# A change to a kernel

A Trainium2 kernel in raw Bass. Each change is traced through the code before it is run; then its result is given, and at the end why.

## The inputs

From the reference program:

~~~python
kernel_name = 'mk_early_fusion_embed_d2_tok_img512_r4_c29094'
~~~

The reference program's inputs, by name, type and shape:

~~~text
x: float32 [32, 3, 224, 224]
x_txt: int32 [32, 77]
L0_tok_conv_w: float32 [768, 128]
L0_tok_conv_b: float32 [128]
L0_tok_cls_token: float32 [1, 1, 128]
L0_tok_pos_embed: float32 [1, 197, 128]
L0_tok_ln1_w: float32 [4, 128]
L0_tok_ln1_b: float32 [4, 128]
L0_tok_qkv_w: float32 [4, 128, 384]
L0_tok_qkv_b: float32 [4, 384]
L0_tok_proj_w: float32 [4, 128, 128]
L0_tok_proj_b: float32 [4, 128]
L0_tok_ln2_w: float32 [4, 128]
L0_tok_ln2_b: float32 [4, 128]
L0_tok_fc1_w: float32 [4, 128, 256]
L0_tok_fc1_b: float32 [4, 256]
L0_tok_fc2_w: float32 [4, 256, 128]
L0_tok_fc2_b: float32 [4, 128]
L0_tok_norm_w: float32 [128]
L0_tok_norm_b: float32 [128]
L0_txt_word2sememe: float32 [8000, 512]
L0_txt_W: float32 [512, 128]
L0_attn_w_qkv: float32 [384, 128]
L0_attn_w_agg: float32 [128, 128]
L0_attn_b_agg: float32 [128]
L0_ffn_ln_in_g: float32 [128]
L0_ffn_ln_in_b: float32 [128]
L0_ffn_router_w: float32 [128, 16]
L0_ffn_router_b: float32 [16]
L0_ffn_ew1: float32 [16, 128, 512]
L0_ffn_eb1: float32 [16, 512]
L0_ffn_ew2: float32 [16, 512, 128]
L0_ffn_eb2: float32 [16, 128]
L0_ffn_sw1: float32 [128, 256]
L0_ffn_sb1: float32 [256]
L0_ffn_sw2: float32 [256, 128]
L0_ffn_sb2: float32 [128]
L0_ffn_ff_ln_g: float32 [128]
L0_ffn_ff_ln_b: float32 [128]
L0_ffn_ff_w1: float32 [128, 512]
L0_ffn_ff_b1: float32 [512]
L0_ffn_ff_w2: float32 [512, 128]
L0_ffn_ff_b2: float32 [128]
L1_attn_W_qkv: float32 [128, 384]
L1_attn_b_qkv: float32 [384]
L1_attn_W_out: float32 [128, 128]
L1_attn_b_out: float32 [128]
L1_attn_W_gate: float32 [128, 128]
L1_attn_b_gate: float32 [128]
L1_attn_pos_bias: float32 [43, 8]
L1_attn_scale_embed: float32 [43, 16]
L1_attn_if_gain: float32 [8]
L1_attn_disp_amp: float32 [8]
L1_ffn_Wg: float32 [128, 8]
L1_ffn_W1: float32 [8, 128, 256]
L1_ffn_b1: float32 [8, 256]
L1_ffn_W2: float32 [8, 256, 128]
L1_ffn_b2: float32 [8, 128]
~~~

## The kernel

This version passes the check below. Parts that the changes do not touch are left out, as marked.

~~~python
import math
from contextlib import ExitStack
import concourse.bass as bass
from concourse import mybir
F32 = mybir.dt.float32
BF16 = mybir.dt.bfloat16
I32 = mybir.dt.int32
ACT = mybir.ActivationFunctionType
ALU = mybir.AluOpType
AX = mybir.AxisListType
P = 128
BATCH = 32
HEADS, HD = 8, 16
SLOT = 32
EPS = 1e-5
# ... lines 16 to 32 left out
def rsqrt(e, linked, v, y, s):
    linked(e.tensor_scalar(y.bitcast(I32), v.bitcast(I32), -0.5, RSQRT_MAGIC, ALU.mult, ALU.add))
    for _ in range(3):
        linked(e.tensor_tensor(s, y, y, ALU.mult))
        linked(e.scalar_tensor_tensor(s, s, -0.5, v, ALU.mult, ALU.mult))
        linked(e.scalar_tensor_tensor(y, s, 1.5, y, ALU.add, ALU.mult))
def chain(e, sig):
    count = [0]
    def linked(ins):
        count[0] += 1
        ins.then_inc(sig, 1)
        e.wait_ge(sig, count[0])
    return linked, count
def attention_phase(nc, tag, H, tokens, group, layers, w, ident, identb, mask_in):
    geo = Geometry(tokens)
    T, nt = tokens, geo.tiles
    G, rounds = group, BATCH // group
    N = layers * rounds
    mlp = "fc1" in w
    wide = nt * T <= 512
    jobs = [(h, list(range(nt))) for h in range(HEADS)] if wide else \
        [(h, [t]) for h in range(HEADS) for t in range(nt)]
    Jb = len(jobs)
    J = G * Jb
# ... lines 57 to 78 stand in the diff
                tick[j + PV_LAG].append(("pv", j // Jb, j))
            for g in range(G):
                end = (g + 1) * Jb + PV_LAG
                tick[end - 1].append(("os", g, 0))
                tick[end + 1].append(("o", g, 0))
                tick[end + 4].append(("oT", g, 0))
# ... lines 85 to 96 stand in the diff
    needs = {"yT": 1, "qk": 2, "v": 1, "m": 1, "o": 2, "oT": 1, "proj": 1, "y2T": 1, "fc1": 2, "fc2": 1}
    with ExitStack() as ctx:
        sems = Semaphores(nc, ctx)
        def sb(name, shape, dt=F32):
            return ctx.enter_context(nc.sbuf_tensor(f"{tag}_{name}", shape, dt))
        def signal(name):
            return sems.take(f"{tag}_{name}")
# ... lines 104 to 107 left out
        rowp = sb("rowp", [P, 2, P])
        Wp = sb("Wp", [P, 2, P])
        if mlp:
            W1 = sb("W1", [P, 2, 2 * P])
            W2 = sb("W2", [P, 2, 2, P])
# ... lines 113 to 118 stand in the diff
        rest = sb("rest", [P, G, 2, T])
        parts = sb("parts", [P, G, 2, 3, T], BF16)
        Mx = sb("Mx", [P, G, nt, HEADS])
        Mr = sb("Mr", [P, G, nt, HEADS])
        Mp = sb("Mp", [P, G, nt, 3, HEADS], BF16)
        MT = sb("MT", [3 * HEADS, G, T], BF16)
        QS = sb("QS", [P, 2, G, HEADS, T], BF16)
        KS = sb("KS", [P, 2, G, HEADS, T], BF16)
        VA = sb("VA", [P, 2, G, nt, HEADS, SLOT])
        PR = sb("PR", [P, SLOTS, JW])
        OS = sb("OS", [P, 2, T])
        RD = sb("RD", [P, 2, nt, 4])
# ... lines 131 to 151 stand in the diff
        qk_ready = signal("qk_ready")
        split1 = signal("split1")
        split2 = signal("split2")
        split3 = signal("split3")
        parts_ready = signal("parts_ready")
        spilled = [signal(f"spilled{g}") for g in range(G)]
        stacked = [signal(f"stacked{g}") for g in range(G)]
# ... lines 159 to 177 left out
        weights_in = signal("weights_in")
        numbers = range(gready[0].num, weights_in.num + 1)
        ready = sems.take(f"{tag}_ready")
        def group_of(r):
            return H[:, bass.ds(r * G, G), :, :]
        def weight_loads(to, stages, layers_of):
            def one(name, stage):
                return w[name][bass.ds(layers_of[stage], 1)]
            loads = []
            if "A" in stages:
                loads += [(Wqk[:, to, :], one("qkv", "A")[:, :, 0:2 * P].rearrange("o a b -> (o a) b")),
                          (Wv[:, to, :], one("qkv", "A")[:, :, 2 * P:3 * P].rearrange("o a b -> (o a) b")),
                          (bvm[:, to, :, :], one("bvm", "A").rearrange("o p t c -> (o p) t c")),
                          (colsA[:, to, :], one("cols", "A").rearrange("o a b -> (o a) b")),
                          (rowp[:, to, :], one("rows", "A")[:, 0, :].to_broadcast([P, P]))]
            if "B" in stages:
                loads += [(Wp[:, to, :], one("proj", "B").rearrange("o a b -> (o a) b"))]
            if "C" in stages:
                loads += [(W1[:, to, :], one("fc1", "C").rearrange("o a b -> (o a) b")),
                          (W2[:, to, :, :], one("fc2", "C").rearrange("o (c a) b -> (o a) c b", a=P)),
# ... lines 198 to 215 stand in the diff
                for b in range(2):
# ... lines 217 to 224 stand in the diff
                    use[ev, g, i] = (uses % 2, uses // 2)
                    uses += 1
            qb = 1 - q
            scores = [x for x in order if x[0] in ("s", "st")]
            suse = {(ev, j): (u % 4, u // 4) for u, (ev, g, j) in enumerate(scores)}
# ... lines 230 to 251 stand in the diff
                            e.dma_start(QS[96 + p:97 + p, q, g, :, :], MT[p * HEADS:(p + 1) * HEADS, g, :])\
                                .then_inc(m_stacked, 16)
                if "A" in stages:
                    e.wait_ge(m_stacked, 48 * G)
                if loads:
                    e.wait_ge(weights_in, 16 * len(loads))
# ... lines 258 to 262 left out
            def filled(e, key):
                b, k = use[key]
                e.wait_ge(gready[b], k + 1)
                return GB[b], gfree[b]
            @block.tensor
# ... lines 268 to 275 stand in the diff
                        mm.then_inc(done, 1)
                    if ev == "qk":
                        e.wait_ge(yT_ready, g + 1)
                        for x in range(2):
                            bank, done = bank_of(e, (ev, g, x))
                            e.matmul(bank[:, 0:T], Wqk[:, q, x * P:(x + 1) * P], yT[:, g, :],
                                     start=True, stop=True).then_inc(done, 1)
                    if ev == "v":
                        bank, done = bank_of(e, (ev, g, 0))
                        for t in range(nt):
                            mm = e.matmul(bank[:, t * P:(t + 1) * P], yT[:, g, geo.start[t]:geo.start[t] + P],
                                          Wv[:, q, :], start=True, stop=True)
# ... lines 288 to 295 stand in the diff
                        for i, t in enumerate(ts):
                            mm = e.matmul(SB[b][:, i * T:(i + 1) * T],
                                          QS[0:96, q, g, h, geo.start[t]:geo.start[t] + P],
                                          KS[0:96, q, g, h, :], start=True, stop=True)
                        mm.then_inc(sready[b], 1)
                    if ev == "st":
                        h, ts = jobs[j % Jb]
# ... lines 303 to 305 left out
                        for i, t in enumerate(ts):
                            mm = e.matmul(SB[b][:, i * T:(i + 1) * T],
                                          KS[0:99, qb, g, h, geo.start[t]:geo.start[t] + P],
                                          QS[0:99, qb, g, h, :], start=True, stop=True)
# ... lines 310 to 318 left out
                    if ev == "pv":
                        h, ts = jobs[j % Jb]
                        if j % Jb == 0 and g > 0:
                            e.wait_ge(os_ready, g)
                        e.wait_ge(p_ready, j + 1)
                        for i, t in enumerate(ts):
# ... lines 325 to 348 left out
                            mm = e.matmul(bank[:, t * P:(t + 1) * P], OT[:, g, t, :], Wp[:, q, :],
                                          start=True, stop=True)
                        mm.then_inc(done, 1)
                    if ev == "fc1":
# ... lines 353 to 359 stand in the diff
                        bank, done = bank_of(e, (ev, g, 0))
                        for t in range(nt):
                            for x in range(2):
                                mm = e.matmul(bank[:, t * P:(t + 1) * P],
# ... lines 364 to 367 left out
            def _(e):
                def turned(g, ev, dst, cols, wcol, bcol, ready):
                    bank, free = filled(e, (ev, g, 0))
                    for t in range(nt):
                        o = geo.own[t]
                        a = e.activation(dst[:, geo.start[t] + o:geo.start[t] + P],
                                         bank[:, t * P + o:(t + 1) * P], ACT.Identity,
                                         scale=cols[:, wcol:wcol + 1], bias=cols[:, bcol:bcol + 1])
                    a.then_inc(ready, 1)
                    e.wait_ge(ready, g + 1)
                    e.sem_inc(free, 1)
                for ev, g, j in order:
# ... lines 380 to 386 stand in the diff
                            e.activation(qk32[:, g, x, :], bank[:, 0:T], ACT.Identity,
                                         bias=colsA[:, q, x:x + 1]).then_inc(free, 1)
                        e.wait_ge(gfree[use[ev, g, 1][0]], use[ev, g, 1][1] + 1)
                        e.sem_inc(qk_ready, 1)
                    if ev == "st":
# ... lines 392 to 395 left out
                        e.activation(PR[:, j % SLOTS, :], SB[b][:, 0:JW], ACT.Exp, scale=HD ** -0.5)\
# ... lines 397 to 399 left out
                    if ev == "os":
                        e.wait_ge(pv_done, (g + 1) * Jb)
# ... lines 402 to 412 left out
                    if ev == "fc1":
                        if g > 1:
                            b, k = use["fc2", g - 2, 0]
                            e.wait_ge(gready[b], k + 1)
                        for x in range(2):
                            bank, free = filled(e, (ev, g, x))
                            e.activation(hid[:, g % 2, x, :], bank[:, 0:T], ACT.Gelu,
# ... lines 420 to 425 stand in the diff
                    hA = group_of(groups["A"])
                if "C" in stages:
                    hC = group_of(groups["C"])
                for ev, g, j in order:
                    if ev == "qk":
# ... lines 431 to 433 left out
                        for x in range(2):
                            e.wait_ge(split1, 2 * g + 1 + x)
                            e.tensor_tensor(rest[:, g, x, :], qk32[:, g, x, :], parts[:, g, x, 2 * x, :],
                                            ALU.subtract).then_inc(split2, 1)
# ... lines 438 to 444 stand in the diff
                    if ev == "y2T":
                        e.wait_ge(z2_ready, g + 1)
                        e.tensor_tensor(hC[:, g, :, :], hC[:, g, :, :],
                                        rowf[:, q:q + 1, :].to_broadcast([P, nt, P]), ALU.add)\
                            .then_inc(h2_biased, 1)
                if "A" in stages:
                    e.wait_ge(h_biased, G)
            @block.vector
# ... lines 453 to 486 stand in the diff
                            e.tensor_tensor(parts[:, g, x, 2 - 2 * x, :], rest[:, g, x, :], parts[:, g, x, 1, :],
                                            ALU.subtract).then_inc(parts_ready, 1)
                    if ev == "v":
                        bank, free = filled(e, (ev, g, 0))
                        for t in range(nt):
                            ins = e.scalar_tensor_tensor(
                                VA[:, q, g, t, :, 0:HD],
                                bank[:, t * P:(t + 1) * P].rearrange("p (h d) -> p h d", d=HD),
                                mask[:, t:t + 1], bvm[:, q, t, :].rearrange("p (h d) -> p h d", d=HD),
                                ALU.mult, ALU.add)
                        ins.then_inc(free, 1)
                    if ev == "s":
                        h, ts = jobs[j % Jb]
# ... lines 500 to 504 left out
                        if j % Jb == Jb - 1:
                            e.wait_ge(sfree[b], k + 1)
                            linked(e.tensor_copy(Mp[:, g, :, 0, :], Mx[:, g, :, :]))
                            linked(e.tensor_tensor(Mr[:, g, :, :], Mx[:, g, :, :], Mp[:, g, :, 0, :], ALU.subtract))
                            linked(e.tensor_copy(Mp[:, g, :, 1, :], Mr[:, g, :, :]))
                            e.tensor_tensor(Mp[:, g, :, 2, :], Mr[:, g, :, :], Mp[:, g, :, 1, :],
                                            ALU.subtract).then_inc(mp_ready, 1)
# ... lines 512 to 521 left out
                    if ev == "o":
                        for x in range(2):
                            bank, free = filled(e, (ev, g, x))
                            o4 = bank[:, 0:nt * P].rearrange("p (t h s) -> p t h s", t=nt, s=SLOT)
                            linked(e.reciprocal(RD[:, x, :, :], o4[:, :, :, HD]))
                            e.tensor_tensor(
                                ON[:, g, :, x * 64:(x + 1) * 64].rearrange("p t (h d) -> p t h d", d=HD),
                                o4[:, :, :, 0:HD], RD[:, x, :, :].unsqueeze(3).to_broadcast([P, nt, 4, HD]),
                                ALU.mult).then_inc(free, 1)
# ... lines 531 to 533 left out
                    if ev == "proj":
                        bank, free = filled(e, (ev, g, 0))
                        e.tensor_tensor(hs["B"][:, g, :, :], bank[:, 0:nt * P].rearrange("p (t c) -> p t c", c=P),
                                        hs["B"][:, g, :, :], ALU.add).then_inc(free, 1)
                    if ev == "fc2":
                        e.wait_ge(h2_biased, g + 1)
                        bank, free = filled(e, (ev, g, 0))
# ... lines 541 to 555 stand in the diff
                stages = "ABC" if mlp else "AB"
                round_at(i * 2 + p, stages, p, stages)
        for n in (N, N + 1):
            if in_flight(n):
                round_at(n - 2, in_flight(n), n % 2, in_flight(n + 1))
        sems.finish()
def ffn_phase(nc, tag, src, dst, cfg, w, ident):
# ... lines 563 to 567 left out
    NCH = sum(n for _, n in units)
    tokens = src.shape[0]
    GT = 4
# ... lines 571 to 573 left out
    with ExitStack() as ctx:
        sems = Semaphores(nc, ctx)
        def sb(name, shape, dt=F32):
            return ctx.enter_context(nc.sbuf_tensor(f"{tag}_{name}", shape, dt))
        def signal(name):
            return sems.take(f"{tag}_{name}")
        W1 = sb("W1", [P, NCH * P])
# ... lines 581 to 592 left out
        X = sb("X", [P, full * GT + 1, P])
        Y = sb("Y", [P, GT, P])
        Z = sb("Z", [P, GT, P])
        yT = sb("yT", [P, GT * P])
# ... lines 597 to 610 left out
        st6 = sb("st6", [P, GT, 6])
        mv = sb("mv", [P, GT, 2])
        var = sb("var", [P, GT])
        rs = sb("rs", [P, GT])
        tmp = sb("tmp", [P, GT])
        banks = [ctx.enter_context(nc.psum_tensor(f"{tag}_ps{i}", [P, 512], F32)) for i in range(8)]
        HB, YB, GB = banks[0:4], banks[4:6], banks[6]
        first = signal("first")
        z_ready = signal("z_ready")
        gready = signal("gready")
        gfree = signal("gfree")
        yT_ready = signal("yT_ready")
# ... lines 623 to 633 left out
        numbers = range(first.num, own.num + 1)
        loaded = sems.take(f"{tag}_loaded")
        stored = sems.take(f"{tag}_stored")
        loads = [(X[:, 0:full * GT, :], src[0:full * GT * P, :].rearrange("(t p) c -> p t c", p=P)),
                 (X[0:left, full * GT, :], src[full * GT * P:tokens, :]),
                 (W1[:, :], w["w1"]), (W2[:, :, :], w["w2"].rearrange("(k p) c -> p k c", p=P)),
# ... lines 640 to 642 left out
        if ffc:
            loads += [(F1[:, :], w["f1"]), (F2[:, :, :], w["f2"].rearrange("(k p) c -> p k c", p=P)),
                      (FB1[:, :], w["fb1"]), (FB2[:, :], w["fb2"].to_broadcast([P, P]))]
        with nc.Block() as block:
            @block.sync
            def _(e):
                for to, fr in loads:
                    e.dma_start(to, fr).then_inc(loaded, 16)
                e.wait_ge(loaded, 16 * len(loads))
# ... lines 652 to 655 left out
        def one_round(block, r, nt, rows):
            N = (nt - 1) * P + rows
            steps = []
            for u in range(len(units)):
                steps.append(("up", u))
                if u:
                    steps.append(("down", u - 1))
            steps.append(("down", len(units) - 1))
            hb_count = {}
            k = 0
            for u, (_, n) in enumerate(units):
# ... lines 667 to 677 left out
            def _(e):
# ... lines 679 to 683 left out
                def turn(count):
                    e.wait_ge(z_ready, count)
                    general()
                    for t in range(nt):
                        mm = e.transpose(GB[:, t * P:t * P + rows], Z[0:rows, t, :], ident[0:rows, 0:rows])
                    mm.then_inc(gready, 1)
                def up(u):
                    w1 = W1 if u < U else F1
                    at, n = chunk_list(u)
                    for c in range(n):
# ... lines 694 to 696 left out
                        e.matmul(HB[k % 4][:, 0:N], w1[:, (at + c) * P:(at + c + 1) * P], yT[:, 0:N],
                                 start=True, stop=True).then_inc(h_filled, 1)
                def down(u):
                    w2 = W2 if u < U else F2
                    at, n = chunk_list(u)
                    e.wait_ge(h_ready, hb_count[u] + n)
                    e.wait_ge(y_added, u)
                    for t in range(nt):
                        for c in range(n):
                            mm = e.matmul(YB[u % 2][0:rows, t * P:(t + 1) * P],
                                          hid[:, u % 2, c, t * P:t * P + rows], w2[:, at + c, :],
# ... lines 708 to 710 left out
                e.wait_ge(yT_ready, 1)
                general()
                for t in range(nt):
                    mm = e.matmul(GB[0:rows, t * E:(t + 1) * E], yT[:, t * P:t * P + rows], WR[:, :],
                                  start=True, stop=True)
                mm.then_inc(gready, 1)
                for n, (what, u) in enumerate(steps):
# ... lines 718 to 731 left out
                if ffc:
                    turn(2)
                    e.wait_ge(yT_ready, 2)
# ... lines 735 to 737 left out
            def _(e):
                def turned(count, use, c0):
                    e.wait_ge(gready, use)
                    if count == 2:
                        e.wait_ge(h_filled, hb_count[U])
                    if inner or count == 2:
                        ins = e.activation(yT[:, 0:N], GB[:, 0:N], ACT.Identity,
                                           scale=col[:, c0:c0 + 1], bias=col[:, c0 + 1:c0 + 2])
                    else:
                        ins = e.activation(yT[:, 0:N], GB[:, 0:N], ACT.Identity)
                    ins.then_inc(yT_ready, 1)
                    e.wait_ge(yT_ready, count)
                    e.sem_inc(gfree, 1)
                def hidden(u):
                    b1 = B1 if u < U else FB1
                    at, n = chunk_list(u)
                    if u > 1:
                        e.wait_ge(y_filled, u - 1)
                    for c in range(n):
                        k = hb_count[u] + c
                        e.wait_ge(h_filled, k + 1)
                        e.activation(hid[:, u % 2, c, 0:N], HB[k % 4][:, 0:N], act,
                                     bias=b1[:, at + c:at + c + 1]).then_inc(h_ready, 1)
                turned(1, 1, 0)
                e.wait_ge(lg_ready, 1)
                e.activation(pe_[0:rows, 0:nt, :], lg[0:rows, 0:nt, :], ACT.Exp,
# ... lines 764 to 766 left out
                e.activation(combT[:, 0:N], GB[0:K, 0:N], ACT.Identity).then_inc(cT_ready, 1)
# ... lines 768 to 771 left out
                if ffc:
                    turned(2, 5, 2)
                    hidden(U)
            @block.gpsimd
            def _(e):
                if inner:
                    e.wait_ge(z_ready, 1)
                    e.tensor_tensor(out[0:rows, 0:nt, :], x_of(), Y[0:rows, 0:nt, :], ALU.add)\
                        .then_inc(x_ready, 1)
                    e.wait_ge(x_ready, 1)
                    e.tensor_tensor(out[0:rows, 0:nt, :], out[0:rows, 0:nt, :],
                                    FB2[0:rows, :].unsqueeze(1).to_broadcast([rows, nt, P]), ALU.add)\
                        .then_inc(x_ready, 1)
            @block.vector
            def _(e):
                linked, _n = chain(e, own)
                def norm(x, y):
                    for t in range(nt):
                        ins = e.bn_stats(st6[0:rows, t, :], x[:, t, :])
                    linked(ins)
                    for t in range(nt):
                        ins = e.bn_aggr(mv[0:rows, t, :], st6[0:rows, t, :])
                    linked(ins)
                    linked(e.tensor_scalar(var[0:rows, 0:nt], mv[0:rows, 0:nt, 1], EPS, None, ALU.add))
                    rsqrt(e, linked, var[0:rows, 0:nt], rs[0:rows, 0:nt], tmp[0:rows, 0:nt])
                    for t in range(nt):
                        ins = e.tensor_scalar(y[0:rows, t, :], x[:, t, :], mv[0:rows, t, 0:1],
                                              rs[0:rows, t:t + 1], ALU.subtract, ALU.mult)
                    return ins
                if inner:
                    linked(norm(x_of(), Y))
                    norm(Y[0:rows, 0:nt, :], Z).then_inc(z_ready, 1)
                else:
                    norm(x_of(), Z).then_inc(z_ready, 1)
                L, G_, C, PK = (a[0:rows, 0:nt, :] for a in (lg, gate, comb, pick))
                e.wait_ge(gready, 2)
                linked(e.tensor_tensor(L, GB[0:rows, 0:nt * E].rearrange("p (t e) -> p t e", e=E),
                                       RB[0:rows, :].unsqueeze(1).to_broadcast([rows, nt, E]), ALU.add))
                e.sem_inc(gfree, 1)
                linked(e.tensor_reduce(big[0:rows, 0:nt], L, AX.X, ALU.max))
                e.tensor_tensor(L, L, big[0:rows, 0:nt].unsqueeze(2).to_broadcast([rows, nt, E]),
                                ALU.subtract).then_inc(lg_ready, 1)
                e.wait_ge(e_ready, 1)
                linked(e.tensor_reduce(tot[0:rows, 0:nt], pe_[0:rows, 0:nt, :], AX.X, ALU.add))
                linked(e.reciprocal(tot[0:rows, 0:nt], tot[0:rows, 0:nt]))
                linked(e.tensor_tensor(G_, pe_[0:rows, 0:nt, :],
                                       tot[0:rows, 0:nt].unsqueeze(2).to_broadcast([rows, nt, E]), ALU.mult))
# ... lines 819 to 830 left out
                linked(e.tensor_tensor(PK, PK, L, ALU.add))
                e.tensor_tensor(comb[0:rows, 0:nt, 0:E], PK, G_, ALU.mult).then_inc(comb_ready, 1)
# ... lines 833 to 838 left out
                for u in range(U):
                    e.wait_ge(y_filled, u + 1)
                    e.wait_ge(y_added, u + 1)
                    for t in range(nt):
                        ins = e.scalar_tensor_tensor(acc[0:rows, t, :], YB[u % 2][0:rows, t * P:(t + 1) * P],
                                                     comb[0:rows, t, u:u + 1], acc[0:rows, t, :],
                                                     ALU.mult, ALU.add)
                    ins.then_inc(y_added, 1)
                e.wait_ge(y_added, U + 1)
                if ffc:
                    norm(acc[0:rows, 0:nt, :], Z).then_inc(z_ready, 1)
                    e.wait_ge(x_ready, 2)
                    linked(e.tensor_tensor(out[0:rows, 0:nt, :], out[0:rows, 0:nt, :], acc[0:rows, 0:nt, :], ALU.add))
                    e.wait_ge(y_filled, U + 1)
                    e.tensor_tensor(out[0:rows, 0:nt, :],
                                    YB[U % 2][0:rows, 0:nt * P].rearrange("p (t c) -> p t c", c=P),
                                    out[0:rows, 0:nt, :], ALU.add).then_inc(out_ready, 1)
                else:
                    e.tensor_tensor(out[0:rows, 0:nt, :], acc[0:rows, 0:nt, :], x_of(), ALU.add)\
                        .then_inc(out_ready, 1)
            @block.sync
            def _(e):
                e.wait_ge(out_ready, 1)
                if isinstance(r, int):
                    to = dst[GT * P * r:GT * P * r + N, :]
                    e.dma_start(to, out[0:rows, 0, :]).then_inc(stored, 16)
                else:
                    to = dst[bass.ds(r * (GT * P), GT * P), :].rearrange("(t p) c -> p t c", p=P)
# ... lines 867 to 869 left out
        with nc.Fori(0, full) as r:
            with nc.Block(no_gpsimd_drain=True) as block:
                one_round(block, r, GT, P)
            nc.all_engine_barrier(sems_to_clear=clear)
        with nc.Block(no_gpsimd_drain=True) as block:
            one_round(block, full, 1, left)
# ... lines 876 to 880 left out
def dilated_phase(nc, tag, src, dst, w, ident, group=2):
    T = w["tokens"]
    geo = Geometry(T)
    nt = geo.tiles
    OFF = offsets_of(T)
    NO = len(OFF)
    STRIP = P // HEADS
    NS = -(-NO // STRIP)
    PAD = OFF[-1]
    G, rounds = group, BATCH // group
    KO = NO * HEADS
    with ExitStack() as ctx:
        sems = Semaphores(nc, ctx)
        def sb(name, shape, dt=F32):
            return ctx.enter_context(nc.sbuf_tensor(f"{tag}_{name}", shape, dt))
        def signal(name):
            return sems.take(f"{tag}_{name}")
# ... lines 898 to 908 left out
        X = sb("X", [P, BATCH, nt, P])
        Z = sb("Z", [P, G, nt, P])
        yT = sb("yT", [P, G, T])
# ... lines 912 to 924 left out
        st6 = sb("st6", [P, G, nt, 6])
        mv = sb("mv", [P, G, nt, 2])
        var = sb("var", [P, G * nt])
        rs = sb("rs", [P, G * nt])
        tmp = sb("tmp", [P, G * nt])
        banks = [ctx.enter_context(nc.psum_tensor(f"{tag}_ps{i}", [P, 512], F32)) for i in range(8)]
        SB, GB, BB, AB = banks[0:3], banks[3:5], banks[5:7], banks[7]
        order = [("ln", g, 0) for g in range(G)]
        order += [(ev, g, 0) for g in range(G) for ev in ("yT", "qkv")]
        for g in range(G):
            for i in range(NO):
                order.append(("sc", g, i))
                if g and i in (4, 14, 20):
                    order.append((("soft", "norm", "AT")[(4, 14, 20).index(i)], g - 1, 0))
            order.append(("strips", g, 0))
        for g in range(G):
            for i in range(NO):
                order.append(("pv", g, i))
                if g == 0 and G > 1 and i in (4, 14, 20):
                    order.append((("soft", "norm", "AT")[(4, 14, 20).index(i)], G - 1, 0))
            order.append(("gated", g, 0))
            order.append(("proj", g, 0))
        needs = {"yT": 1, "qkv": 4, "soft": nt, "AT": NS, "proj": 1}
        use, uses = {}, 0
        for ev, g, _ in order:
# ... lines 950 to 954 left out
        z_ready = signal("z_ready")
        yT_ready = signal("yT_ready")
# ... lines 957 to 976 left out
        srcb = src.rearrange("(b t) c -> b t c", b=BATCH)
        dstb = dst.rearrange("(b t) c -> b t c", b=BATCH)
        loads = [(X[:, :, t, :], srcb[:, geo.start[t]:geo.start[t] + P, :].rearrange("b p c -> p b c"))
# ... lines 980 to 984 left out
        with nc.Block() as block:
            @block.sync
            def _(e):
                for to, fr in loads:
                    e.dma_start(to, fr).then_inc(loaded, 16)
                e.wait_ge(loaded, 16 * len(loads))
            @block.vector
            def _(e):
# ... lines 993 to 996 left out
                e.wait_ge(loaded, 16 * len(loads))
                e.tensor_scalar(cols[:, 5:7], cols[:, 3:5], 0.5, None, ALU.mult)
                e.tensor_scalar(se[:, :], se[:, :], 1.0, HD ** -0.5, ALU.add, ALU.mult).then_inc(built, 1)
                e.tensor_tensor(eff[:, :], pb[:, :, 1], pb[:, :, 2], ALU.mult).then_inc(built, 1)
                e.wait_ge(built, 3)
                e.tensor_tensor(eff[:, :], eff[:, :], pb[:, :, 0], ALU.add)
                for i in range(NO):
                    at = (i % STRIP) * HEADS
                    e.tensor_scalar(sel[:, i, at:at + HEADS], heads[:, :], se[:, i:i + 1], None, ALU.mult)
        def one_round(block, r):
# ... lines 1007 to 1015 left out
            def _(e):
# ... lines 1017 to 1030 left out
                for ev, g, i in order:
                    if ev == "yT":
                        e.wait_ge(z_ready, g + 1)
# ... lines 1034 to 1037 left out
                    if ev == "qkv":
                        e.wait_ge(yT_ready, g + 1)
# ... lines 1040 to 1090 left out
            def _(e):
                for ev, g, i in order:
                    if ev == "yT":
# ... lines 1094 to 1098 left out
                        a.then_inc(yT_ready, 1)
                        e.wait_ge(yT_ready, g + 1)
# ... lines 1101 to 1122 left out
                    if ev == "norm":
                        e.wait_ge(lg_ready, g + 1)
                        e.activation(sm[:, :, 0:KO], sm[:, :, 0:KO], ACT.Exp).then_inc(e_ready, 1)
# ... lines 1126 to 1137 left out
            def _(e):
                for g in range(G):
                    e.wait_ge(z_ready, g + 1)
                    e.tensor_tensor(out[:, g, :, :], xb(g), bo[:, :].unsqueeze(1).to_broadcast([P, nt, P]),
                                    ALU.add).then_inc(x_ready, 1)
            @block.vector
            def _(e):
# ... lines 1145 to 1147 left out
                for ev, g, i in order:
                    if ev == "ln" and g == 0:
# ... lines 1150 to 1160 left out
                        for x in range(G):
# ... lines 1162 to 1164 left out
                            ins.then_inc(z_ready, 1)
                    if ev == "sc":
# ... lines 1167 to 1172 left out
                        at = PAD - OFF[i]
                        e.tensor_tensor(PR[:, j % 4, c:T], q[:, g, c:T], kpad[:, g, at + c:at + T], ALU.mult)\
                            .then_inc(prod_ready, 1)
                    if ev == "soft":
                        if g > 0:
                            e.wait_ge(AT_ready, g)
                        for t in range(nt):
                            bank, free = filled(e, (ev, g, t))
                            e.tensor_tensor(sm4[:, t], bank[:, 0:KO].rearrange("p (o h) -> p o h", h=HEADS),
                                            mask[:, t, :].unsqueeze(2).to_broadcast([P, NO, HEADS]),
                                            ALU.add).then_inc(free, 1)
# ... lines 1184 to 1199 left out
                    if ev == "pv":
# ... lines 1201 to 1205 left out
                        at = PAD - c
                        e.tensor_tensor(AV[:, j % 3, c:T], BB[j % 2][:, c:T], vpad[:, g, at + c:at + T],
                                        ALU.mult).then_inc(av_ready, 1)
# ... lines 1209 to 1214 left out
                    if ev == "proj":
                        e.wait_ge(x_ready, g + 1)
                        bank, free = filled(e, (ev, g, 0))
                        e.tensor_tensor(out[:, g, :, :], bank[:, 0:nt * P].rearrange("p (t c) -> p t c", c=P),
                                        out[:, g, :, :], ALU.add).then_inc(out_ready, 1)
# ... lines 1220 to 1235 left out
def embed_phase(nc, H, hA, w, ident, group=4):
    GRID, PX, CH = 14, 16, 3
    geo = Geometry(GRID * GRID + 1)
    nt, T = geo.tiles, geo.tokens
# ... lines 1240 to 1242 left out
    G, rounds = group, BATCH // group
    with ExitStack() as ctx:
        sems = Semaphores(nc, ctx)
        def sb(name, shape, dt=F32):
            return ctx.enter_context(nc.sbuf_tensor(f"emb_{name}", shape, dt))
        def signal(name):
            return sems.take(f"emb_{name}")
        CW = sb("CW", [K, PX, P])
# ... lines 1251 to 1282 left out
        loads = [(CW[:, :, :], w["conv"].rearrange("(k x) d -> k x d", x=PX)), (cols[:, :], w["cols"]),
                 (WT[:, :, :], w["W"].rearrange("(k p) d -> p k d", p=P)), (idx[:, :], w["idx"])]
        loads += [(pos[:, t, :], w["pos"][geo.start[t]:geo.start[t] + P, :]) for t in range(nt)]
        with nc.Block() as block:
            @block.sync
            def _(e):
                for to, fr in loads:
                    e.dma_start(to, fr).then_inc(loaded, 16)
                e.wait_ge(loaded, 16 * len(loads))
            @block.vector
            def _(e):
                e.wait_ge(loaded, 16 * len(loads))
# ... lines 1295 to 1297 left out
                e.tensor_tensor(idx[:, :], idx[:, :], low[:, :], ALU.add).then_inc(set_up, 1)
                e.wait_ge(set_up, 2)
                e.tensor_scalar(idx[:, :], idx[:, :], 0.0, float(w["vocab"] - 1), ALU.max, ALU.min)
        def one_round(block, r):
            order = []
# ... lines 1303 to 1310 left out
            def _(e):
                for g in range(G):
                    for c in range(CH):
                        src = w["x"][bass.ds(r * G + g, 1), c].rearrange("o (a p) x -> p (o a) x", p=PX)
                        e.dma_start(XI[c * PX:(c + 1) * PX, g, :, :], src).then_inc(arrived[g], 16)
# ... lines 1316 to 1384 left out
            def _(e):
                linked, _n = chain(e, own)
                e.tensor_copy(idg[:, :], idx[:, bass.ds(r * G, G)]).then_inc(id_ready, 1)
                for ev, g in order:
# ... lines 1389 to 1394 left out
                    if ev == "turn":
                        e.wait_ge(tb_filled, g + 1)
                        h = H[:, bass.ds(r * G + g, 1), :, :].rearrange("p o t c -> p (o t) c")
                        e.tensor_tensor(h, TB[g % 2][:, 0:nt * P].rearrange("p (t c) -> p t c", c=P),
                                        pos[:, :, :], ALU.add).then_inc(h_ready, 1)
# ... lines 1400 to 1404 left out
def final_norm_phase(nc, H, hA, wb, group=4):
    geo = Geometry(197)
    nt, T, G, rounds = geo.tiles, geo.tokens, group, BATCH // group
    with ExitStack() as ctx:
        sems = Semaphores(nc, ctx)
        def sb(name, shape):
            return ctx.enter_context(nc.sbuf_tensor(f"fin_{name}", shape, F32))
        W = sb("W", [P, 2, P])
        N = sb("N", [P, G, nt, P])
        st6 = sb("st6", [P, G, nt, 6])
        mv = sb("mv", [P, G, nt, 2])
        var, rs, tmp = (sb(x, [P, G * nt]) for x in ("var", "rs", "tmp"))
# ... lines 1417 to 1428 left out
        with nc.Fori(0, rounds) as r:
            with nc.Block(no_gpsimd_drain=True) as block:
                @block.vector
                def _(e):
# ... lines 1433 to 1446 left out
                    for g in range(G):
# ... lines 1448 to 1451 left out
                        e.tensor_tensor(N[:, g, :, :], N[:, g, :, :],
                                        W[:, 0:1, :].to_broadcast([P, nt, P]), ALU.mult).then_inc(n_ready, 1)
                @block.gpsimd
                def _(e):
                    for g in range(G):
                        e.wait_ge(n_ready, g + 1)
                        e.tensor_tensor(N[:, g, :, :], N[:, g, :, :], W[:, 1:2, :].to_broadcast([P, nt, P]),
                                        ALU.add).then_inc(out_ready, 1)
                @block.sync
                def _(e):
                    for g in range(G):
                        e.wait_ge(out_ready, g + 1)
                        to = rowsA[bass.ds(r * G + g, 1)].rearrange("o t c -> (o t) c")
                        e.dma_start(to[0:P, :], N[:, g, 0, :]).then_inc(stored, 16)
                        e.dma_start(to[P:T, :], N[geo.own[1]:P, g, 1, :]).then_inc(stored, 16)
# ... lines 1467 to 1524 left out
def kernel(**inputs):
# ... lines 1526 to 1544 left out
    OFF = offsets_of(TOKENS)
    NO, STRIP = len(OFF), P // HEADS
# ... lines 1547 to 1563 left out
    d = {
        "ident": np.eye(P, dtype=np.float32),
        "x": a["x"], "idx": a["x_txt"].T, "table": a["L0_txt_word2sememe"], "txt_W": a["L0_txt_W"],
# ... lines 1567 to 1612 left out
~~~

## The check

Each version is built for the chip and then run in the instruction-level simulator with its race detector on. The run must end, and the outputs must be finite and agree with the reference within bounds. A version can fail by a data race, a semaphore race, a deadlock, NaN or inf, wrong values, a read of memory that it has not written, or a refusal by the build. The simulator fills memory that was never written with NaN and refuses most reads of bytes that still belong to an earlier tile. The race detector takes semaphore waits and drains, with what follows from them, as order. Queue order serves between TensorE's matmuls and transposes, except in the row-tile case below; on another engine it does not order a compute instruction's write after an earlier compute instruction's read, whatever the distance. It also counts as data races, when nothing orders them, two engines on one PSUM bank and 32-partition quadrant, reads included; two matmuls from different row tiles of one tiling mode into one bank and quadrant; and two Pool instructions in which different Q7 cores both read or both write the same 16 partitions, the cores being counted from each operand's start partition. A wait on an engine's compute instruction covers its earlier compute instructions. Most reads of SBUF or PSUM bytes last written under another tensor's name are refused, padding included.

## Change 1, to the kernel above

~~~diff
--- before.py
+++ after.py
@@ -57,22 +57,22 @@
     JW = (nt if wide else 1) * T
     PV_LAG = 3
     SLOTS = 6
-    PAIR = 2 if wide else 1
-    FIRST_S, PER_G = (20, 10) if wide else (32, 26)
-    def order_of(stages):
-        tick = [[] for _ in range(J + FIRST_S + PER_G * G + 40)]
+    LOADS_BEFORE = ("m", 1, 0) if wide else ("m", 0, 0)
+    FIRST_S = 14 if wide else 26
+    def order_of(stages, upcoming):
+        tick = [[] for _ in range(J + FIRST_S + Jb * G + 40)]
         b_end = J if "B" in stages else 0
         if "A" in stages:
-            lead = FIRST_S - (10 if wide else 18) if "B" in stages else 0
             for g in range(G):
-                at = lead + g * (3 if wide else 6)
+                at = g * (3 if wide else 5)
                 tick[at].append(("yT", g, 0))
                 tick[at + 1].append(("qk", g, 0))
                 tick[at + 2].append(("v", g, 0))
-                tick[at + 5].append(("split", g, 0))
-                for j in range(Jb):
-                    tick[FIRST_S + g * PER_G + j].append(("s", g, g * Jb + j))
-                tick[FIRST_S + g * PER_G + Jb + 2].append(("m", g, 0))
+                tick[at + 6].append(("split", g, 0))
+                tick[(at if g in (0, G - 1) else at + 4) + 6].append(("stack", g, 0))
+                for j in range(g * Jb, (g + 1) * Jb):
+                    tick[FIRST_S + j].append(("s", g, j))
+                tick[FIRST_S + (g + 1) * Jb + 2].append(("m", g, 0))
         if "B" in stages:
             for j in range(J):
                 tick[j].append(("st", j // Jb, j))
@@ -85,12 +85,13 @@
                 tick[end + 6].append(("proj", g, 0))
         if "C" in stages:
             for g in range(G):
-                at = max(b_end, 4) + 1 + 4 * g
-                tick[at - 5].append(("z2", g, 0))
-                tick[at].append(("y2T", g, 0))
-                tick[at + 2].append(("fc1", g, 0))
-                tick[at + 7].append(("fc2", g, 0))
-        order = [("ln", 0, 0)] if stages != "B" else []
+                tick[11 + 5 * g].append(("y2T", g, 0))
+                tick[max(b_end, 16) + 1 + 4 * g].append(("fc1", g, 0))
+                tick[max(b_end, 16) + 6 + 4 * g].append(("fc2", g, 0))
+            tick[1].append(("lnC", 0, 0))
+        if "A" in upcoming:
+            tick[3 * G + 4].append(("lnA", 0, 0))
+        order = []
         for t in tick:
             order += t
         return order
@@ -113,6 +114,7 @@
             colsC = sb("colsC", [P, 2, 8])
             rowf = sb("rowf", [P, 2, P])
         mask = sb("mask", [P, nt])
+        table = sb("table", [P, 2])
         Z = sb("Z", [P, G, nt, P])
         yT = sb("yT", [P, G, T])
         qk32 = sb("qk32", [P, G, 2, T])
@@ -131,21 +133,19 @@
         ON = sb("ON", [P, G, nt, P])
         OT = sb("OT", [P, G, nt, P])
         if mlp:
-            Z2 = sb("Z2", [P, 2, nt, P])
-            y2T = sb("y2T", [P, 2, T])
+            Z2 = sb("Z2", [P, G, nt, P])
+            y2T = sb("y2T", [P, G, T])
             hid = sb("hid", [P, 2, 2, T])
-        K2 = (2 if mlp else 1) * G * nt
-        st6 = sb("st6", [P, K2, 6])
-        mv = sb("mv", [P, K2, 2])
-        var = sb("var", [P, K2])
-        rs = sb("rs", [P, K2])
-        tmp = sb("tmp", [P, K2])
+        st6 = sb("st6", [P, G * nt, 6])
+        mv = sb("mv", [P, G * nt, 2])
+        var = sb("var", [P, G * nt])
+        rs = sb("rs", [P, G * nt])
+        tmp = sb("tmp", [P, G * nt])
         banks = [ctx.enter_context(nc.psum_tensor(f"{tag}_ps{i}", [P, 512], F32)) for i in range(8)]
         SB, OB, GB = banks[0:4], banks[4:6], banks[6:8]
         scr = nc.dram_tensor(f"{tag}_scr", (G, P, 2, 3, T), BF16).ap()
         gready = [signal(f"gready{i}") for i in range(2)]
         gfree = [signal(f"gfree{i}") for i in range(2)]
-        z_ready = signal("z_ready")
         z2_ready = signal("z2_ready")
         yT_ready = signal("yT_ready")
         y2T_ready = signal("y2T_ready")
@@ -198,18 +198,16 @@
                           (colsC[:, to, :], one("cols", "C").rearrange("o a b -> (o a) b")),
                           (rowf[:, to, :], one("rows", "C")[:, 1, :].to_broadcast([P, P]))]
             return loads
-        first = weight_loads(0, "A", {"A": 0})
         with nc.Block() as block:
             @block.vector
             def _(e):
                 e.memset(KS[96:128, :, :, :, :], -1.0)
                 e.memset(VA[:, :, :, :, :, :], 0.0)
+                e.memset(table[:, :], 0.0)
             @block.sync
             def _(e):
                 e.dma_start(mask[:, :], mask_in).then_inc(ready, 16)
-                for dst, src in first:
-                    e.dma_start(dst, src).then_inc(ready, 16)
-                e.wait_ge(ready, 16 * (1 + len(first)))
+                e.wait_ge(ready, 16)
         with nc.Block() as block:
             @block.vector
             def _(e):
@@ -217,8 +215,8 @@
                     for t in range(nt):
                         e.tensor_copy(VA[:, b, :, t, :, HD],
                                       mask[:, t:t + 1].unsqueeze(2).to_broadcast([P, G, HEADS]))
-        def one_round(block, stages, q, groups, upcoming, layers_of):
-            order = order_of(stages)
+        def one_round(block, stages, q, groups, upcoming, next_group, layers_of):
+            order = order_of(stages, upcoming)
             use, uses = {}, 0
             for ev, g, _ in order:
                 for i in range(needs.get(ev, 0)):
@@ -230,22 +228,21 @@
             @block.sync
             def _(e):
                 loads = weight_loads(1 - q, upcoming, layers_of)
-                for dst, src in loads:
-                    e.dma_start(dst, src).then_inc(weights_in, 16)
+                loads_at = order.index(LOADS_BEFORE if "A" in stages else order[0])
                 for ev, g, j in order:
                     if ev == "split":
                         e.wait_ge(parts_ready, 2 * (g + 1))
                         e.dma_start(scr[g], parts[:, g, :, :, :]).then_inc(spilled[g], 16)
-                        if g % PAIR == PAIR - 1:
-                            g0 = g - PAIR + 1
-                            for i in range(g0, g + 1):
-                                e.wait_ge(spilled[i], 16)
-                            for x, dst in ((0, QS), (1, KS)):
-                                for row, part in enumerate((0, 1, 2, x, x + 1, 2 * x)):
-                                    e.dma_start(dst[row * HD:(row + 1) * HD, q, g0:g + 1, :, :]
-                                                .rearrange("d g h t -> d (g h) t"),
-                                                scr[g0:g + 1, :, x, part, :]
-                                                .rearrange("g (h d) t -> d (g h) t", d=HD)).then_inc(stacked[g], 16)
+                    if ev == "stack":
+                        e.wait_ge(spilled[g], 16)
+                        for x, dst in ((0, QS), (1, KS)):
+                            for row, part in enumerate((0, 1, 2, x, x + 1, 2 * x)):
+                                e.dma_start(dst[row * HD:(row + 1) * HD, q, g, :, :],
+                                            scr[g, :, x, part, :].rearrange("(h d) t -> d h t", d=HD))\
+                                    .then_inc(stacked[g], 16)
+                    if (ev, g, j) == order[loads_at]:
+                        for dst, src in loads:
+                            e.dma_start(dst, src).then_inc(weights_in, 16)
                     if ev == "m":
                         e.wait_ge(mT_ready, g + 1)
                         for p in range(3):
@@ -268,8 +265,10 @@
             def _(e):
                 for ev, g, j in order:
                     if ev in ("yT", "y2T"):
-                        s, z = (z_ready, Z[:, g, :, :]) if ev == "yT" else (z2_ready, Z2[:, g % 2, :, :])
-                        e.wait_ge(s, g + 1)
+                        z = Z[:, g, :, :]
+                        if ev == "y2T":
+                            z = Z2[:, g, :, :]
+                            e.wait_ge(z2_ready, g + 1)
                         bank, done = bank_of(e, (ev, g, 0))
                         for t in range(nt):
                             mm = e.transpose(bank[:, t * P:(t + 1) * P], z[:, t, :], ident[:, :])
@@ -288,8 +287,8 @@
                         mm.then_inc(done, 1)
                     if ev == "s":
                         h, ts = jobs[j % Jb]
-                        if j % Jb == 0 and g % PAIR == 0:
-                            e.wait_ge(stacked[g + PAIR - 1], 192)
+                        if j % Jb == 0:
+                            e.wait_ge(stacked[g], 192)
                         b, k = suse[ev, j]
                         if k > 0:
                             e.wait_ge(sfree[b], k)
@@ -353,7 +352,7 @@
                         e.wait_ge(y2T_ready, g + 1)
                         for x in range(2):
                             bank, done = bank_of(e, (ev, g, x))
-                            e.matmul(bank[:, 0:T], W1[:, q, x * P:(x + 1) * P], y2T[:, g % 2, :],
+                            e.matmul(bank[:, 0:T], W1[:, q, x * P:(x + 1) * P], y2T[:, g, :],
                                      start=True, stop=True).then_inc(done, 1)
                     if ev == "fc2":
                         e.wait_ge(hid_ready, g + 1)
@@ -380,7 +379,7 @@
                     if ev == "yT":
                         turned(g, ev, yT[:, g, :], colsA[:, q, :], 2, 3, yT_ready)
                     if ev == "y2T":
-                        turned(g, ev, y2T[:, g % 2, :], colsC[:, q, :], 4, 5, y2T_ready)
+                        turned(g, ev, y2T[:, g, :], colsC[:, q, :], 4, 5, y2T_ready)
                     if ev == "qk":
                         for x in range(2):
                             bank, free = filled(e, (ev, g, x))
@@ -420,6 +419,8 @@
                                          bias=colsC[:, q, 6 + x:7 + x]).then_inc(free, 1)
                         e.wait_ge(gfree[use[ev, g, 1][0]], use[ev, g, 1][1] + 1)
                         e.sem_inc(hid_ready, 1)
+                        if g == G - 1:
+                            e.activation(table[:, 1:2], table[:, 0:1], ACT.Exp)
             @block.gpsimd
             def _(e):
                 if "A" in stages:
@@ -438,7 +439,6 @@
                         e.wait_ge(split2, 2 * g + 2)
                         e.tensor_copy(parts[:, g, :, 1, :], rest[:, g, :, :]).then_inc(split3, 1)
                     if ev == "split":
-                        e.wait_ge(z_ready, g + 1)
                         e.tensor_tensor(hA[:, g, :, :], hA[:, g, :, :],
                                         rowp[:, q:q + 1, :].to_broadcast([P, nt, P]), ALU.add)\
                             .then_inc(h_biased, 1)
@@ -453,34 +453,33 @@
             def _(e):
                 linked, links = chain(e, own)
                 hs = {s: group_of(groups[s]) for s in stages}
-                normed = [s for s in "AC" if s in stages]
-                def normalised(at, g, stage, out, ready):
-                    k = (normed.index(stage) * G + g) * nt
+                def statistics(h):
+                    for i in range(G * nt):
+                        ins = e.bn_stats(st6[:, i, :], h[:, i // nt, i % nt, :])
+                    linked(ins)
+                    for i in range(G * nt):
+                        ins = e.bn_aggr(mv[:, i, :], st6[:, i, :])
+                    linked(ins)
+                    linked(e.tensor_scalar(var[:, :], mv[:, :, 1], EPS, None, ALU.add))
+                    rsqrt(e, linked, var[:, :], rs[:, :], tmp[:, :])
+                def normalised(h, g, out):
                     for t in range(nt):
-                        ins = e.tensor_scalar(out[:, t, :], hs[stage][:, g, t, :], mv[:, k + t, 0:1],
-                                              rs[:, k + t:k + t + 1], ALU.subtract, ALU.mult)
-                    ins.then_inc(ready, 1)
+                        i = g * nt + t
+                        ins = e.tensor_scalar(out[:, t, :], h[:, g, t, :], mv[:, i, 0:1], rs[:, i:i + 1],
+                                              ALU.subtract, ALU.mult)
+                    return ins
                 for ev, g, j in order:
-                    if ev == "ln":
-                        k = 0
-                        for s in normed:
-                            for i in range(G):
-                                for t in range(nt):
-                                    ins = e.bn_stats(st6[:, k, :], hs[s][:, i, t, :])
-                                    k += 1
-                        linked(ins)
-                        for i in range(k):
-                            ins = e.bn_aggr(mv[:, i, :], st6[:, i, :])
-                        linked(ins)
-                        linked(e.tensor_scalar(var[:, 0:k], mv[:, 0:k, 1], EPS, None, ALU.add))
-                        rsqrt(e, linked, var[:, 0:k], rs[:, 0:k], tmp[:, 0:k])
+                    if ev == "lnA":
+                        h = group_of(next_group)
+                        statistics(h)
                         if "A" in stages:
-                            for i in range(G):
-                                normalised(ev, i, "A", Z[:, i, :, :], z_ready)
-                    if ev == "z2":
-                        if g > 1:
-                            e.wait_ge(y2T_ready, g - 1)
-                        normalised(ev, g, "C", Z2[:, g % 2, :, :], z2_ready)
+                            e.wait_ge(yT_ready, G)
+                        for i in range(G):
+                            normalised(h, i, Z[:, i, :, :])
+                    if ev == "lnC":
+                        statistics(hs["C"])
+                        for i in range(G):
+                            normalised(hs["C"], i, Z2[:, i, :, :]).then_inc(z2_ready, 1)
                     if ev == "split":
                         e.wait_ge(split3, g + 1)
                         for x in range(2):
@@ -541,15 +540,16 @@
                         e.tensor_tensor(hs["C"][:, g, :, :], bank[:, 0:nt * P].rearrange("p (t c) -> p t c", c=P),
                                         hs["C"][:, g, :, :], ALU.add).then_inc(free, 1)
         def in_flight(n):
-            return ("A" if n < N else "") + ("B" if 0 <= n - 1 < N else "") + ("C" if mlp and 0 <= n - 2 < N else "")
+            return ("A" if 0 <= n < N else "") + ("B" if 0 <= n - 1 < N else "") + ("C" if mlp and 0 <= n - 2 < N else "")
         def round_at(n, stages, q, upcoming):
             groups = {"A": (n + 2) % rounds, "B": (n + 1) % rounds, "C": n % rounds}
+            next_group = (n + 3) % rounds
             layers_of = {"A": (n + 3) // rounds % layers, "B": (n + 2) // rounds % layers,
                          "C": (n + 1) // rounds % layers}
             with nc.Block(no_gpsimd_drain=True) as block:
-                one_round(block, stages, q, groups, upcoming, layers_of)
+                one_round(block, stages, q, groups, upcoming, next_group, layers_of)
             nc.all_engine_barrier(sems_to_clear=numbers)
-        for n in (0, 1):
+        for n in (-1, 0, 1):
             round_at(n - 2, in_flight(n), n % 2, in_flight(n + 1))
         with nc.Fori(0, N // 2 - 1) as i:
             for p in range(2):
~~~

### Trace

1. Hunks in order.
- `order_of`: drops `PAIR` and `PER_G`; new ticks, a `stack` event, `lnC` at tick 1, `lnA` at `3 * G + 4`.
- `table` is added; `Z2` and `y2T` grow from 2 to `G` slots; `st6`, `mv`, `var`, `rs`, `tmp` become `G * nt` wide; `z_ready` goes.
- The first weight loads leave the setup block; `table` is memset there.
- `one_round` gets `next_group`. On sync, weight loads move to just before the `LOADS_BEFORE` event in rounds with stage A, and stacking goes per group.
- PE: `yT` loses its wait, `s` waits on its own `stacked[g]`. ACT: `y2T[:, g, :]` and a dummy Exp. Pool: `split` loses its wait.
- Vector: `statistics` and `normalised` replace `ln` and `z2`.
- A round -1 is added.

2. Round -1. `in_flight(-1)` is "", upcoming is "A", `q = -1 % 2 = 1`, and `round_at(-3, ...)` gives `next_group = 0` and A layer `0 // rounds = 0`. The order is `[("lnA",0,0)]`, so `order.index(order[0])` is 0 and the loads go to buffer `1 - q = 0`. Round 0 has `q = 0` and reads buffer 0. Does anyone wait for those loads? `e.wait_ge(weights_in, 16 * len(loads))` ends the sync stream, so the barrier follows their completion. The `m_stacked` and `h_biased` waits are guarded by stage A and fall away. The bytes that the removed setup DMAs delivered arrive before round 0.

3. `Z` without `z_ready`. Round n's transposes read what `lnA` wrote in round n-1. Between them stand the block end and `nc.all_engine_barrier`; only the block end waives the Pool drain, and Vector wrote `Z`. Within a round, `lnA` overwrites `Z` while PE reads it for stage A. Vector does `e.wait_ge(yT_ready, G)`. ACT increments `yT_ready` only after `filled` waited for the bank's transposes, so at value G all G groups have been read. Round -1 has no such reader and skips the wait.

4. Scratch reuse on Vector. Queue order does not order a write after a read here. `lnC` ends with `normalised` reading `mv` and `rs`, with no local wait; could `lnA` overwrite them? Its first writes are `bn_stats` into `st6`, whose previous reader `bn_aggr` was linked. `linked(ins)` then waits on the last `bn_stats`, and that wait covers earlier Vector instructions, the normalising ones included. Only afterwards does `bn_aggr` write `mv`, with `var`, `tmp` and `rs` later. Each rsqrt step is linked too, so no stale scalar operand is read. With `G * nt` entries, loops fill every column that `var[:, :]` uses.

5. H regions. At argument n, C, B, A and next are n, n+1, n+2 and n+3 modulo `rounds`. With G = 4, `rounds` is 8: four different groups. Pool's early `hA += rowp` therefore does not meet `lnA`'s reads; the statistics of this A group were read one round back, behind a barrier. The value is also the old one, the LN input before the projection bias. The next group's previous-layer C stage ran at argument n+3-8 = n-5, so its data is complete. For C, Pool adds `rowf` after `z2_ready >= g + 1`, thus after both statistics and normalisation read group g. `fc2` still waits for `h2_biased`.

6. Loop ends. The last looped round carries upcoming "ABC" though A is over. Its `lnA` reads group N % rounds = 0, while C, B and A are on groups 5, 6 and 7; it writes a `Z` nobody uses. Rounds N and N+1 have upcoming "C" and "", hence no `lnA`; an empty load list waits for nothing.

7. Deadlock on ticks, G = 4, wide, `Jb = 8`. `yT` is at 0, 3, 6, 9; `lnA` at 16; so the required four `yT` lie before it. Narrow: `yT` at 0, 5, 10, 15, again below 16. `split` is at 6, 9, 12, 15 and `stack` at 6, 13, 16, 15. The first uses by `s` are at 14, 22, 30, 38. Does PE at tick 14 wait for anything later? `stacked[0]` comes from tick 6. Group 2's stack at 16 precedes 30. Narrow stacks are at 6, 15, 20, 21, against an `s` start of 26. Sync's first `m` is at 24 wide, and its score dependencies are already served.

8. C ticks. `y2T` is at 11, 16, 21, 26. In a C-only round `fc1` is at 17, 21, 25, 29 and `fc2` at 22, 26, 30, 34. `fc1` group 1 and `y2T` group 2 share tick 21, but `fc1` needs group 1's `y2T` from 16. ACT's `fc1` group 2 waits for `fc2` group 0 at 22, below 25. In ABC the base is 32, later still. The largest wide tick, 50, is inside a list of 32+14+32+40. GB bank numbering comes from the same order on every engine.

9. Stack DMAs. Two tensors times six rows give 12 DMAs, 192 on `stacked[g]`, which PE awaits in full. `spilled[g]` at 16 precedes the reads of `scr`. Every group's stack is awaited by its `s`, so `scr` and `parts` are free for the next round. Targets use slot `q`, while `st` reads `qb`. The rearrangement `(h d) t -> d h t` matches the `[16, 8, T]` destination, with dim 0 carrying the partitions.

10. Weight loads placed late. `("m",1,0)` occurs once in every wide order with A; otherwise index 0 serves. Destinations are slot `1 - q`, read last in the previous round.

11. `table`. Vector memsets both columns in the setup block; a block end precedes any round. ACT reads column 0 and writes column 1, SBUF to SBUF, once per round, with a barrier between rounds. Nothing consumes column 1. The Trainium skill's ScalarE page says an activation needs its set loaded, which the back end arranges.

12. Space. For T = 197, nt = 2, `Z2` adds 2048 bytes and `y2T` 1576, less some statistics scratch: small growth. The full sum cannot be formed from the printed lines, nor is the call's group size printed.

13. The riskiest new access is `lnA` overwriting `Z` while stage A still uses it; `e.wait_ge(yT_ready, G)` closes it, and the linked `bn_stats` closes the `mv`/`rs` reuse. No fault remains from the printed lines; the residual risk is in hidden group size and omitted lines. The forecast is that it passes.

Verdict before the run: it passes the check (chance of passing: 87 in 100).

### Result

The version passed the check.

## Why change 1 passed

A near version deadlocked:

~~~text
DeadlockException: Deadlock detected!
simulate(): machine quiescent with 16 timeline(s) still parked — deadlock:
  Core 0: ACT waits for PE, PE waits for ACT.
  The program has branches, so an instruction said to be still to come may never run.
  Core 0: ACT is stuck at I-6042 (Activation, kernel.py:418): vit_gready0 (Sem110) is 0 and must be >= 1. PE I-5982 (Matmult, kernel.py:355) would add 1, but PE is stuck at it; 7 more instructions would add to it.
[cut]
~~~

From that version to this one:

~~~diff
--- before.py
+++ after.py
@@ -87,6 +87,6 @@
             for g in range(G):
                 tick[11 + 5 * g].append(("y2T", g, 0))
-                tick[b_end + 1 + 4 * g].append(("fc1", g, 0))
-                tick[b_end + 6 + 4 * g].append(("fc2", g, 0))
+                tick[max(b_end, 16) + 1 + 4 * g].append(("fc1", g, 0))
+                tick[max(b_end, 16) + 6 + 4 * g].append(("fc2", g, 0))
             tick[1].append(("lnC", 0, 0))
         if "A" in upcoming:
~~~

The easiest place to break was the order of `y2T` and `fc1` in a round that holds only stage C.

Every engine walks one `order`. For `fc1`, PE runs `e.wait_ge(y2T_ready, g + 1)`. ACT raises `y2T_ready` only at the `y2T` event, after PE's transposes, so `y2T` of a group must come before its `fc1`. That rule comes from the code.

In a C-only round `b_end` is 0. Assuming four groups, the near version put `fc1` at ticks 1, 5, 9, 13, while `y2T` stood at 11, 16, 21, 26. PE therefore met `fc1` first and waited for a `y2T_ready` that only its own later transposes could lead to. ACT meanwhile waited in `fc1` for the bank.

The message agrees. ACT is stuck at the Activation I-6042, with `vit_gready0` at 0 where 1 is needed. PE is stuck at the Matmult I-5982, which would add that 1, and "PE waits for ACT". The message does not print PE's semaphore; `y2T_ready` is the likely one.

`tick[max(b_end, 16) + 1 + 4 * g]` moves `fc1` to 17, 21, 25, 29, behind `y2T` in every group. `fc2` follows at 22, 26, 30, 34, so ACT's wait on `fc2` of group g - 2 is also served in order. With stage B, the wide `b_end` is 32 and the `max` changes nothing.

The trace in hindsight. Step 8 decided it: it worked out the C-only ticks and saw that `fc1` of group 1 needs the `y2T` of tick 16. The near version's run confirms that this was the real danger, though step 13 ranked the overwrite of `Z` as riskiest.

Step 11 is false in "once per round": the Exp on `table` sits under `fc1` with `g == G - 1`, so it runs only in rounds with stage C, not in rounds -1, 0 and 1. Step 10's "otherwise index 0 serves" holds only for orders without stage A: a narrow order with A uses the index of `("m", 0, 0)`.

Steps 5 to 8 and the byte counts of step 12 took G = 4, which is not printed; step 12 says so. The pass settles the doubt about space, since the version was built, and the doubt about hidden lines for the simulator only; a run on the chip is not run.

To carry over. When events in a shared per-engine order move to fixed ticks, recompute the ticks for every stage mix, above all the rounds where a base such as `b_end` is 0, and check that each producer event stays ahead of the event that waits on it.
